# A change to a kernel

A Trainium2 kernel in raw Bass. Each change is traced through the code before it is run; then its result is given, and at the end why.

## The inputs

The reference program's inputs, by name, type and shape:

~~~text
x: float32 [8, 56, 256]
ctx_2048: float32 [8, 1500, 256]
mask_BxS2_ff1: float32 [8, 1500]
L0_xattn_Wq: float32 [256, 2048]
L0_xattn_Wk: float32 [256, 512]
L0_xattn_Wv: float32 [256, 512]
L0_xattn_Wo: float32 [2048, 256]
L0_xattn_q_norm_w: float32 [128]
L0_xattn_k_norm_w: float32 [128]
L0_ffn_gate_w: float32 [256, 8]
L0_ffn_w_gate: float32 [8, 256, 176]
L0_ffn_w_up: float32 [8, 256, 176]
L0_ffn_w_down: float32 [8, 176, 256]
L0_ffn_sw_gate: float32 [256, 352]
L0_ffn_sw_up: float32 [256, 352]
L0_ffn_sw_down: float32 [352, 256]
L1_xattn_Wq: float32 [256, 256]
L1_xattn_bq: float32 [256]
L1_xattn_Wk: float32 [256, 256]
L1_xattn_bk: float32 [256]
L1_xattn_Wv: float32 [256, 256]
L1_xattn_bv: float32 [256]
L1_xattn_Wqf: float32 [64, 16]
L1_xattn_Wkf: float32 [64, 16]
L1_xattn_Wo: float32 [256, 256]
L1_xattn_bo: float32 [256]
L1_ffn_router_weight: float32 [8, 256]
L1_ffn_gate_up_proj: float32 [8, 352, 256]
L1_ffn_down_proj: float32 [8, 256, 176]
L1_ffn_sh_gate_w: float32 [704, 256]
L1_ffn_sh_up_w: float32 [704, 256]
L1_ffn_sh_down_w: float32 [256, 704]
L1_ffn_shared_gate_w: float32 [1, 256]
~~~

## The kernel

This version passes the check below. Parts that the changes do not touch are left out, as marked.

~~~python
from contextlib import ExitStack
import concourse.bass as bass
from concourse import mybir
F32 = mybir.dt.float32
F32R = mybir.dt.float32r
ALU = mybir.AluOpType
ACT = mybir.ActivationFunctionType
AX = mybir.AxisListType.X
B = 8
S = 56
D = 256
DC = D // 128
NTOK = B * S
TT = 4
TP = NTOK // TT
# ... lines 16 to 21 left out
NH = 16
HD = 128
G = 4
HG = NH // G
# ... lines 26 to 28 left out
NJ = NH * S // TP
HE = 16
FD = 64
FEAT = NH * FD
# ... lines 33 to 39 left out
RING = 6
GROUP = RING // 2
# ... lines 42 to 44 left out
def wait(eng, sem, value):
    if isinstance(value, int) and value <= 0:
        return
    eng.wait_ge(sem, value)
# ... lines 49 to 68 left out
def mm3(nc, out, w_hi, w_lo, x_hi, x_lo, start, stop):
    nc.tensor.matmul(out, w_lo, x_hi, start=start, stop=False, skip_group_check=True)
    nc.tensor.matmul(out, w_hi, x_lo, start=False, stop=False, skip_group_check=True)
    return nc.tensor.matmul(out, w_hi, x_hi, start=False, stop=stop, skip_group_check=True)
def layernorm_transposed(nc, name, x, xnT, ident, halves=None):
    with ExitStack() as ctx:
        p = Phase(nc, ctx, name)
        stats = p.sb("stats", [TP, TT, 6])
        mv = p.sb("mv", [TP, TT, 2])
        var = p.sb("var", [TP, TT])
        rstd = p.sb("rstd", [TP, TT])
        tmp = p.sb("tmp", [TP, TT])
        xn = p.sb("xn", [TP, TT, D])
# ... lines 82 to 85 left out
        newton, xn_done, turned_done, copied = (p.sem(s) for s in ("newton", "xn_done", "turned_done", "copied"))
# ... lines 87 to 89 left out
        def _(dve):
# ... lines 91 to 93 left out
            for t in range(TT):
                dve.wait_ge(stats_done, t + 1)
                nc.vector.bn_aggr(mv[:, t, :], stats[:, t, :]).then_inc(mv_done, 1)
            dve.wait_ge(mv_done, TT)
            nc.vector.tensor_scalar(var[:], mv[:, :, 1], LN_EPS, None, ALU.add).then_inc(var_done, 1)
            dve.wait_ge(guess_done, 2)
            nc.vector.tensor_tensor(tmp[:], rstd[:], rstd[:], ALU.mult).then_inc(newton, 1)
            dve.wait_ge(newton, 1)
            nc.vector.tensor_tensor(tmp[:], tmp[:], var[:], ALU.mult).then_inc(newton, 1)
            dve.wait_ge(newton, 2)
            nc.vector.tensor_scalar(tmp[:], tmp[:], -0.5, 1.5, ALU.mult, ALU.add).then_inc(newton, 1)
            dve.wait_ge(newton, 3)
            nc.vector.tensor_tensor(rstd[:], rstd[:], tmp[:], ALU.mult).then_inc(newton, 1)
            dve.wait_ge(newton, 4)
            for t in range(TT):
                nc.vector.tensor_scalar(xn[:, t, :], x[:, t, :], mv[:, t, 0:1], rstd[:, t:t + 1],
                                        ALU.subtract, ALU.mult).then_inc(xn_done, 1)
            for c in range(DC):
                dve.wait_ge(turned_done, c + 1)
                nc.vector.tensor_copy(xnT[:, c, :], turned[:, c, 0:NTOK]).then_inc(copied, 1)
            if halves:
                for c in range(DC):
                    dve.wait_ge(hi_done, c + 1)
                    nc.vector.tensor_tensor(halves[1][:, c, :], xnT[:, c, :], halves[0][:, c, :].bitcast(F32),
                                            ALU.subtract).then_inc(copied, 1)
            dve.wait_ge(copied, 2 * DC if halves else DC)
        @block.scalar
        def _(act):
            nc.scalar.preload_act_table_set(LN_EXP)
            act.wait_ge(var_done, 2)
            nc.scalar.activation(rstd[:], var[:], ACT.Ln, bias=eps[0:TP, 0:1]).then_inc(guess_done, 1)
            act.wait_ge(guess_done, 1)
            nc.scalar.activation(rstd[:], rstd[:], ACT.Exp, scale=-0.5, bias=eps[0:TP, 0:1]).then_inc(guess_done, 1)
            if halves:
                for c in range(DC):
                    act.wait_ge(copied, c + 1)
                    nc.scalar.activation(halves[0][:, c, :], xnT[:, c, :], ACT.Copy).then_inc(hi_done, 1)
        @block.tensor
        def _(pe):
            for c in range(DC):
                for t in range(TT):
                    if c == 0:
                        pe.wait_ge(xn_done, t + 1)
                    last = nc.tensor.transpose(turned[:, c, t * TP:(t + 1) * TP],
                                               xn[:, t, c * 128:(c + 1) * 128], ident[0:TP, 0:TP])
                last.then_inc(turned_done, 1)
def sums_and_queries(nc, kv, qT, raw, ct, wk0, wv0, a, ident):
    with ExitStack() as ctx:
# ... lines 142 to 152 left out
        vs = p.sb("vs", [KP, RING, NH, RV])
# ... lines 154 to 156 left out
        zeros = p.sb("zeros", [KP, NH, 1])
        x = p.sb("x", [TP, TT, D])
        xn = p.sb("xn", [TP, TT, D])
        stats = p.sb("stats", [TP, TT, 6])
        mv = p.sb("mv", [TP, TT, 2])
        var = p.sb("var", [TP, TT])
        rstd = p.sb("rstd", [TP, TT])
        guess = p.sb("guess", [TP, TT])
        xnT = [p.sb(f"xnT{i}", [128, DC, NTOK], F32R) for i in range(2)]
        raw_q = p.sb("raw_q", [128, DC, 2 * HD])
        wq = [p.sb(f"wq{i}", [128, DC, 2 * HD], F32R) for i in range(2)]
        raw_a = p.sb("raw_a", [128, 2, DC, G * HD])
# ... lines 169 to 171 left out
        work = p.sb("work", [128, 2, NTOK])
        sq = [p.sb(f"sq{i}", [128, 2, NTOK], F32R) for i in range(2)]
# ... lines 174 to 177 left out
        proj = p.ps("proj", [128, 512])
        mean = p.ps("mean", [128, 512])
        w_loaded, w_hi, w_lo = p.sem("w_loaded"), p.sem("w_hi"), p.sem("w_lo")
        const_loaded, fmap_set, f_loaded, f_hi_done, f_split, m_loaded, set0, zeros_set = (p.sem(s) for s in (
            "const_loaded", "fmap_set", "f_loaded", "f_hi_done", "f_split", "m_loaded", "set0", "zeros_set"))
        loaded = [p.sem(f"loaded{c}") for c in range(KC)]
        t_hi, t_lo, k_done, ks_hi, ks_lo = (p.sem(s) for s in ("t_hi", "t_lo", "k_done", "ks_hi", "ks_lo"))
        v_done, v_set, v_mask = (p.sem(s) for s in ("v_done", "v_set", "v_mask"))
        feat_done, kp_low, kp_high, sums_done = (p.sem(s) for s in ("feat_done", "kp_low", "kp_high", "sums_done"))
        kv_taken, kv_turned, tmp_done, kv_done = (p.sem(s) for s in ("kv_taken", "kv_turned", "tmp_done", "kv_done"))
        x_loaded, stats_done, mv_done, var_done, guess_done, newton, xn_done, turned_done, x_hi, x_lo = (
            p.sem(s) for s in ("x_loaded", "stats_done", "mv_done", "var_done", "guess_done", "newton", "xn_done",
                               "turned_done", "x_hi", "x_lo"))
        a_loaded, a_hi, a_lo = (p.sem(s) for s in ("a_loaded", "a_hi", "a_lo"))
        q_loaded, q_hi, q_lo, nw_loaded, nw_done = (p.sem(s) for s in (
            "q_loaded", "q_hi", "q_lo", "nw_loaded", "nw_done"))
        proj_done, proj_free, sq_done, sq_hi, sq_lo, mean_done, mean_free, rs_done = (p.sem(s) for s in (
# ... lines 195 to 201 stand in the diff
            return slice(n, n + 1) if isinstance(n, int) else bass.ds(n, 1)
        def chunks(i, last):
            for c in range(KC):
# ... lines 205 to 216 stand in the diff
                step(i, False, False)
            step(B - 1, False, True)
        @block.sync
        def _(sp):
            def load(i, c):
                wait(sp, t_lo, (i - 1) * KC + c + 1)
                src = a["ctxT"][one(context(i)), :, c * CH:(c + 1) * CH]
                sp.dma_start(raw[:, c], src.rearrange("a (k p) n -> p (a k) n", p=128)).then_inc(loaded[c], 16)
            def load_heads(pair):
                wait(sp, q_lo, pair)
                y = bass.ds(pair * 2 * HD, 2 * HD) if not isinstance(pair, int) else \
                    slice(pair * 2 * HD, (pair + 1) * 2 * HD)
                sp.dma_start(raw_q[:], a["wq0"][:, y].rearrange("(c p) n -> p c n", p=128)).then_inc(q_loaded, 16)
            load(0, 0)
            sp.dma_start(raw_w[:, 0], a["wk1"].rearrange("(c p) n -> p c n", p=128)).then_inc(w_loaded, 16)
            sp.dma_start(raw_w[:, 1], a["wv1"].rearrange("(c p) n -> p c n", p=128)).then_inc(w_loaded, 16)
            sp.dma_start(bk[:], a["bk1"]).then_inc(const_loaded, 16)
# ... lines 234 to 245 left out
            for n, name in enumerate(("wk0", "wv0")):
                sp.dma_start(raw_a[:, n], a[name].rearrange("(c p) n -> p c n", p=128)).then_inc(a_loaded, 16)
# ... lines 248 to 255 left out
        def _(pe):
# ... lines 257 to 284 left out
            def add(i, g):
                n = i * KT + (g + 1) * GROUP
# ... lines 287 to 292 left out
                for t in range(g * GROUP, (g + 1) * GROUP):
# ... lines 294 to 298 left out
                                                    start=(t == 0 and r == 0), stop=(t == KT - 1 and r == 3),
                                                    skip_group_check=True)
                last.then_inc(sums_done, 1)
            def turn(i):
                wait(pe, kv_taken, 4 * (i + 1))
                for n in range(2):
                    last = nc.tensor.transpose(sums[:, 1, n * 128:(n + 1) * 128], sums_sb[:, n * 128:(n + 1) * 128],
                                               ident[:])
                last.then_inc(kv_turned, 1)
            def turn_x():
                for c, bank in enumerate((proj, mean)):
                    for t in range(TT):
                        if c == 0:
                            pe.wait_ge(xn_done, t + 1)
                        last = nc.tensor.transpose(bank[:, t * TP:(t + 1) * TP], xn[:, t, c * 128:(c + 1) * 128],
                                                   ident[0:TP, 0:TP])
                    last.then_inc(turned_done, 1)
# ... lines 316 to 321 stand in the diff
                               c == 0, c == DC - 1)
                last.then_inc(proj_done, 1)
            def mean_square(h, k):
                wait(pe, sq_lo, h + 1)
                wait(pe, mean_free, h + 1)
                for half in (1, 0):
                    last = nc.tensor.matmul(mean[:, 0:NTOK], mean_mat[:], sq[half][:, k, :],
                                            start=(half == 1), stop=(half == 0))
                last.then_inc(mean_done, 1)
            def step(i, first, last):
                for c, to_project, _ in chunks(i, last):
                    for n in range(TPC):
# ... lines 334 to 354 stand in the diff
            pe.wait_ge(f_split, 1)
            pe.wait_ge(set0, 5)
            run_peeled(pe, step)
            add(B - 1, NG - 1)
            turn(B - 1)
        @block.scalar
        def _(act):
            def split(i, c):
                wait(act, loaded[c], 16 * (i + 1))
                wait(act, v_done, (i - 1) * KT + TPC * (c + 1))
                nc.scalar.activation(ct[0][:, c], raw[:, c], ACT.Copy).then_inc(t_hi, 1)
            def keys(i, c, m):
                wait(act, k_done, 2 * (i * KC + c) + m + 1)
                wait(act, feat_done, 2 * ((i - 1) * KT + TPC * (c + 1)))
                for h in range(2):
                    y = slice(64 * h, 64 * (h + 1))
                    nc.scalar.activation(ks[0:64, c, 2 * m + h, :], keys_ps[y, 0:CH], ACT.Identity,
                                         bias=bk[y, m:m + 1]).then_inc(ks_hi, 1)
            def take_sums(i):
                wait(act, sums_done, NG * (i + 1))
                wait(act, kv_turned, i)
                for j in range(4):
                    y = slice(32 * j, 32 * j + RV)
                    nc.scalar.activation(sums_sb[y, :], sums[y, 0, :], ACT.Copy).then_inc(kv_taken, 1)
            def split_heads(pair):
                wait(act, q_loaded, 16 * (pair + 1))
                wait(act, proj_done, 2 * pair)
                nc.scalar.activation(wq[0][:], raw_q[:], ACT.Copy).then_inc(q_hi, 1)
            def square(h, k):
                wait(act, proj_done, h + 1)
                nc.scalar.activation(work[:, k, :], proj[:, 0:NTOK], ACT.Square, bias=zero[:, 0:1]).then_inc(sq_done, 1)
            def root(h, k):
                wait(act, mean_done, h + 1)
                nc.scalar.activation(work[:, k, :], mean[:, 0:NTOK], ACT.Ln, bias=eps[:, 0:1]).then_inc(mean_free, 1)
                wait(act, mean_free, h + 2)
                nc.scalar.activation(work[:, k, :], work[:, k, :], ACT.Exp, scale=-0.5, bias=zero[:, 0:1])\
                    .then_inc(rs_done, 1)
            def step(i, first, last):
                for c, to_project, to_split in chunks(i, last):
                    for n in range(TPC):
                        t = c * TPC + n
                        if t % GROUP == 0:
                            wait(act, sums_done, NG * i + t // GROUP - 1)
# ... lines 398 to 424 stand in the diff
            act.wait_ge(w_loaded, 32)
            for n, w in enumerate((wk, wv)):
                nc.scalar.activation(w[0][:], raw_w[:, n], ACT.Copy).then_inc(w_hi, 1)
            act.wait_ge(set0, 5)
            act.wait_ge(var_done, 1)
            nc.scalar.activation(rstd[:], var[:], ACT.Ln, bias=zero[0:TP, 0:1]).then_inc(guess_done, 1)
            act.wait_ge(guess_done, 1)
            nc.scalar.activation(rstd[:], rstd[:], ACT.Exp, scale=-0.5, bias=zero[0:TP, 0:1]).then_inc(guess_done, 1)
            act.wait_ge(f_loaded, 16 * 8)
            nc.scalar.activation(f2[:, 0, :], fmap[:], ACT.Copy).then_inc(f_hi_done, 1)
            act.wait_ge(const_loaded, 32)
            for m in range(DC):
                keys(0, 0, m)
            split(0, 1)
            run_peeled(act, step)
            take_sums(B - 1)
            act.wait_ge(kv_taken, 4 * B)
        @block.vector
        def _(dve):
            def keys(i, c, m):
                for h in range(2):
                    y = slice(64 * h, 64 * (h + 1))
                    wait(dve, ks_hi, 4 * (i * KC + c) + 2 * m + h + 1)
                    nc.vector.scalar_tensor_tensor(ks[64:128, c, 2 * m + h, :], keys_ps[y, 0:CH],
                                                   bk[y, m:m + 1], ks[0:64, c, 2 * m + h, :].bitcast(F32),
                                                   ALU.add, ALU.subtract).then_inc(ks_lo, 1)
            def read_blocks(i):
# ... lines 452 to 454 left out
                for n in range(2):
                    r = slice(64 * n, 64 * (n + 1))
                    nc.vector.tensor_tensor(tmp[r], bv[r, :, n, :], src[r, :, HE:RV].to_broadcast([64, NP, HE]),
                                            ALU.mult).then_inc(tmp_done, 1)
# ... lines 459 to 466 left out
            def normalise(h, k):
                wait(dve, rs_done, h + 1)
                to = qT[:, one(h), :].rearrange("p a n -> p (a n)")
                nc.vector.scalar_tensor_tensor(to, proj[:, 0:NTOK], nw[:, 2:3], work[:, k, :],
                                               ALU.mult, ALU.mult).then_inc(proj_free, 1)
            def sharpen():
                dve.wait_ge(guess_done, 2)
                nc.vector.tensor_tensor(guess[:], rstd[:], rstd[:], ALU.mult).then_inc(newton, 1)
                dve.wait_ge(newton, 1)
                nc.vector.tensor_tensor(guess[:], guess[:], var[:], ALU.mult).then_inc(newton, 1)
                dve.wait_ge(newton, 2)
                nc.vector.tensor_scalar(guess[:], guess[:], -0.5, 1.5, ALU.mult, ALU.add).then_inc(newton, 1)
                dve.wait_ge(newton, 3)
                nc.vector.tensor_tensor(rstd[:], rstd[:], guess[:], ALU.mult).then_inc(newton, 1)
                dve.wait_ge(newton, 4)
            def step(i, first, last):
                for c, to_project, to_split in chunks(i, last):
                    for n in range(TPC):
                        t = c * TPC + n
                        m = i * KT + t
                        if t % GROUP == 0:
                            wait(dve, sums_done, NG * i + t // GROUP - 1)
                        wait(dve, v_done, m + 1)
                        nc.vector.tensor_scalar(vs[:, t % RING, :, 0:HE],
                                                vals_ps[0:KP, t % 2, 0:D].rearrange("p (h e) -> p h e", e=HE),
                                                masks[:, one(context(i) * KT + t), 0], None, ALU.mult).then_inc(v_set, 1)
                        wait(dve, feat_done, 2 * m + 2)
                        nc.vector.tensor_scalar(kp[:, t % RING, 512:1024], feat[0:KP, 1, :], 0.0, None,
# ... lines 495 to 517 stand in the diff
                            dve.wait_ge(nw_done, 1)
            nc.vector.memset(sums_sb[:], 0.0).then_inc(set0, 1)
            nc.vector.memset(zero[:], 0.0).then_inc(set0, 1)
            nc.vector.memset(eps[:], RMS_EPS).then_inc(set0, 1)
            nc.vector.memset(mean_mat[:].bitcast(F32), 1.0 / HD).then_inc(set0, 1)
            nc.vector.memset(f2[64:128, 1, :].bitcast(F32), 0.0).then_inc(set0, 1)
            dve.wait_ge(x_loaded, 16)
            for t in range(TT):
                nc.vector.bn_stats(stats[:, t, :], x[:, t, :]).then_inc(stats_done, 1)
            for t in range(TT):
                dve.wait_ge(stats_done, t + 1)
                nc.vector.bn_aggr(mv[:, t, :], stats[:, t, :]).then_inc(mv_done, 1)
            dve.wait_ge(mv_done, TT)
            nc.vector.tensor_scalar(var[:], mv[:, :, 1], LN_EPS, None, ALU.add).then_inc(var_done, 1)
            for n, w in enumerate((wk, wv)):
                dve.wait_ge(w_hi, n + 1)
                nc.vector.tensor_tensor(w[1][:], raw_w[:, n], w[0][:].bitcast(F32), ALU.subtract).then_inc(w_lo, 1)
            dve.wait_ge(f_hi_done, 1)
            nc.vector.tensor_tensor(f2[0:64, 1, :], fmap[0:64, :], f2[0:64, 0, :].bitcast(F32),
                                    ALU.subtract).then_inc(f_split, 1)
# ... lines 538 to 545 left out
            dve.wait_ge(proj_free, NH + 1)
        @block.gpsimd
        def _(pool):
            def split(i, c):
                wait(pool, t_hi, i * KC + c + 1)
                nc.gpsimd.tensor_tensor(ct[1][:, c], raw[:, c], ct[0][:, c].bitcast(F32), ALU.subtract).then_inc(t_lo, 1)
            def split_heads(pair):
                wait(pool, q_hi, pair + 1)
                nc.gpsimd.tensor_tensor(wq[1][:], raw_q[:], wq[0][:].bitcast(F32), ALU.subtract).then_inc(q_lo, 1)
            def split_square(h, k):
                wait(pool, sq_hi, h + 1)
                nc.gpsimd.tensor_tensor(sq[1][:, k, :], work[:, k, :], sq[0][:, k, :].bitcast(F32),
                                        ALU.subtract).then_inc(sq_lo, 1)
            def step(i, first, last):
                for c, _, to_split in chunks(i, last):
                    for n in range(TPC):
                        t = c * TPC + n
                        if t % GROUP == 0:
                            wait(pool, sums_done, NG * i + t // GROUP - 1)
# ... lines 565 to 583 stand in the diff
            nc.gpsimd.memset(zeros[:], 0.0).then_inc(zeros_set, 1)
            pool.wait_ge(zeros_set, 1)
            split(0, 1)
            run_peeled(pool, step)
            pool.wait_ge(a_lo, 2)
def softmax_attention(nc, qT, rz, ctx_dram, ctxT_dram, wk, wv, raw_t, ct, ident):
    with ExitStack() as ctx:
        p = Phase(nc, ctx, "att")
        raw_n = p.sb("raw_n", [KP, 2, KT // 2, D])
        cn = [p.sb(f"cn{i}", [KP, KT, D], F32R) for i in range(2)]
        q = [p.sb(f"q{i}", [128, NH, S], F32R) for i in range(2)]
        work = p.sb("work", [128, 2, CH])
        sq = [p.sb(f"sq{i}", [128, 2, CH], F32R) for i in range(2)]
        mean_mat = p.sb("mean_mat", [128, 128], F32R)
        k = [p.sb(f"k{i}", [128, 2, SK], F32R) for i in range(2)]
        pr = p.sb("pr", [TP, 4, SK])
        mn = p.sb("mn", [TP, 4, KC])
# ... lines 601 to 606 left out
        proj = p.ps("proj", [128, 2, 512])
        mean = p.ps("mean", [128, 512])
# ... lines 609 to 651 left out
        def _(pe):
            def key_step(b, u, part, i):
                n = (2 * b + u) * NS + i
                c, g = i // 2, 2 * u + i % 2
                if part == 0:
# ... lines 657 to 659 left out
                    for d in range(DC):
                        last = mm3(nc, proj[:, i % 2, 0:CH], wk[0][:, d, g * HD:(g + 1) * HD],
                                   wk[1][:, d, g * HD:(g + 1) * HD], ct[0][:, c, d, :], ct[1][:, c, d, :], d == 0, d == DC - 1)
                    last.then_inc(proj_done, 1)
                else:
# ... lines 665 to 668 left out
                    for half in (1, 0):
                        last = nc.tensor.matmul(mean[:, 0:CH], mean_mat[:], sq[half][:, i % 2, :],
                                                start=(half == 1), stop=(half == 0))
                    last.then_inc(mean_done, 1)
            def output(b, u, ahead=NS):
# ... lines 674 to 676 left out
                for gi in range(2):
                    w = slice((2 * u + gi) * HD, (2 * u + gi + 1) * HD)
                    x = slice(gi * QG, (gi + 1) * QG)
                    for i in range(DC):
                        last = mm3(nc, mean[:, x], wv[0][:, i, w], wv[1][:, i, w],
# ... lines 682 to 728 left out
            def batch(b, first, last):
                scores(b, 0)
                unit(b, 0, (b, 1), None if first else (b - 1, 1))
# ... lines 732 to 742 left out
        def _(act):
            def split_t(b, n):
# ... lines 745 to 747 left out
                nc.scalar.activation(ct[0][:, c, d, :], raw_t[:, c, d, :], ACT.Copy).then_inc(t_hi, 1)
            def key_step(b, u, part, i):
                n = (2 * b + u) * NS + i
                if part == 0:
                    wait(act, proj_done, n + 1)
                    wait(act, k_lo, n - 1)
                    nc.scalar.activation(work[:, i % 2, :], proj[:, i % 2, 0:CH], ACT.Square,
                                         bias=eps[:, 1:2]).then_inc(sq_done, 1)
                else:
                    wait(act, mean_done, n + 1)
                    nc.scalar.activation(work[:, i % 2, :], mean[:, 0:CH], ACT.Ln, bias=eps[:, 0:1]).then_inc(ln_done, 1)
# ... lines 759 to 770 left out
            def unit(b, u, keys, pieces):
                if keys:
                    key_step(*keys, *SEQ[0])
                for t in range(KT):
                    wait(act, ring_full, (2 * b + u) * NR + NSC + t + 1)
                    wait(act, pv_done, (2 * b + u) * KT + t - 2)
                    nc.scalar.activation(pT[0][:, t % 3, :], ring[0:KP, t % 3, 0:QU], ACT.Copy).then_inc(pT_hi, 1)
# ... lines 778 to 781 left out
                    if pieces is not None and t in SPLIT_AT:
# ... lines 783 to 785 left out
                for i in range(DC):
                    nc.scalar.activation(cs[0][:, i, :], csum[:, i, 0:QU], ACT.Copy).then_inc(cs_hi, 1)
# ... lines 788 to 801 left out
        def _(dve):
            def split_t(b, n):
                wait(dve, t_hi, (b - 1) * PIECES + n + 1)
                x = (slice(None), n // DC, n % DC)
                nc.vector.tensor_tensor(ct[1][x], raw_t[x], ct[0][x].bitcast(F32), ALU.subtract).then_inc(t_lo, 1)
# ... lines 807 to 811 left out
            def split_q(b, half):
                wait(dve, ring_full, (2 * b - 1) * NR + NSC)
                for y in (slice(0, NH // 2), slice(NH // 2, NH)):
                    src = qT[:, y, bass.ds(b * S, S)] if not isinstance(b, int) else qT[:, y, b * S:(b + 1) * S]
                    if half == 0:
                        nc.vector.tensor_scalar(q[0][:, y], src, 1.0, None, ALU.mult).then_inc(q_hi, 1)
                    else:
                        wait(dve, q_hi, 2 * (b + 1))
                        nc.vector.tensor_tensor(q[1][:, y], src, q[0][:, y].bitcast(F32), ALU.subtract).then_inc(q_lo, 1)
            def key_step(b, u, part, i):
# ... lines 822 to 827 left out
                else:
                    wait(dve, rs_done, n + 1)
                    nc.vector.tensor_tensor(work[:, i % 2, :], proj[:, i % 2, 0:CH], work[:, i % 2, :],
                                            ALU.mult).then_inc(k_full, 1)
# ... lines 832 to 835 left out
            def split_sums(b, u):
                for i in range(DC):
                    wait(dve, cs_hi, (2 * b + u) * DC + i + 1)
                    nc.vector.tensor_tensor(cs[1][:, i, :], csum[:, i, 0:QU], cs[0][:, i, :].bitcast(F32),
                                            ALU.subtract).then_inc(cs_lo, 1)
            def output(b, u):
                wait(dve, out_full, 2 * b + u + 1)
                x = bass.ds(b * S, S) if not isinstance(b, int) else slice(b * S, (b + 1) * S)
                nc.vector.tensor_scalar(qT[:, 8 * u:8 * u + 8, x],
                                        mean[:, 0:QU].rearrange("p (h t) -> p h t", t=S), 1.0, None,
                                        ALU.mult).then_inc(out_free, 1)
            def scores(b, u, before):
                for j in range(4):
                    for c in range(KC):
# ... lines 850 to 854 left out
                        nc.vector.tensor_scalar(pr[:, j, c * CH:(c + 1) * CH], ring[0:TP, c, 0:CH], -1.0, 3.0e38,
                                                ALU.mult, ALU.min, accum_out=mn[:, j, c:c + 1]).then_inc(ring_free, 1)
# ... lines 857 to 860 left out
            def unit(b, u, keys, pieces, before):
                if keys:
                    key_step(*keys, *SEQ[0])
                for t in range(KT):
                    wait(dve, pT_hi, (2 * b + u) * KT + t + 1)
                    nc.vector.tensor_tensor(pT[1][:, t % 3, :], ring[0:KP, t % 3, 0:QU],
                                            pT[0][:, t % 3, :].bitcast(F32), ALU.subtract).then_inc(ring_free, 1)
# ... lines 868 to 871 left out
                    if pieces is not None and t in SPLIT_AT:
# ... lines 873 to 886 left out
            def batch(b, first, last):
                before = None if first else (b - 1, 1)
# ... lines 889 to 910 left out
        def _(pool):
            def key_step(b, u, part, i):
                n = (2 * b + u) * NS + i
                c, gi = i // 2, i % 2
                if part == 0:
                    wait(pool, sq_hi, n + 1)
                    nc.gpsimd.tensor_tensor(sq[1][:, i % 2, :], work[:, i % 2, :], sq[0][:, i % 2, :].bitcast(F32),
                                            ALU.subtract).then_inc(sq_lo, 1)
                else:
                    wait(pool, k_hi, n + 1)
                    x = (slice(None), gi, slice(c * CH, (c + 1) * CH))
                    nc.gpsimd.tensor_tensor(k[1][x], work[:, i % 2, :], k[0][x].bitcast(F32),
                                            ALU.subtract).then_inc(k_lo, 1)
            N_AFTER = {11: range(KT)}
            def split_n(b, t):
                half, j = divmod(t, KT // 2)
                wait(pool, n_hi, b * KT + t + 1)
                nc.gpsimd.tensor_tensor(cn[1][:, t, :], raw_n[:, half, j, :], cn[0][:, t, :].bitcast(F32),
                                        ALU.subtract).then_inc(n_lo, 1)
# ... lines 930 to 945 left out
def attention_output(nc, x, x_dram, oT, rz, wo_dram, ident, before, following):
    with ExitStack() as ctx:
        p = Phase(nc, ctx, "wo")
        raw = p.sb("raw", [128, NH, D])
        wo = [p.sb(f"wo{i}", [128, NH, D], F32R) for i in range(2)]
# ... lines 951 to 954 left out
        o = [p.sb(f"o{i}", [128, 2, NH, TP], F32R) for i in range(2)]
# ... lines 956 to 963 left out
        QUARTER = NH // 4
        def heads(i):
# ... lines 966 to 968 left out
        def diagonal(engine, b, half):
            return engine.tensor_tensor(diag[half][:, b % 2], ident[0:TP, None, 0:TP].to_broadcast([TP, NJ, TP]),
                                        rz2[half][:, b * NJ:(b + 1) * NJ].unsqueeze(2).to_broadcast([TP, NJ, TP]),
                                        ALU.mult)
        @block.sync
        def _(sp):
            for i in range(4):
                y = slice(i * QUARTER * HD, (i + 1) * QUARTER * HD)
                sp.dma_start(raw[:, heads(i), :], wo_dram[y, :].rearrange("(h p) n -> p h n", p=128))\
# ... lines 978 to 981 left out
        def _(dve):
# ... lines 983 to 986 left out
            nc.vector.tensor_tensor(rz2[1][:], rz[:], rz_r[:].bitcast(F32), ALU.subtract).then_inc(rz_lo, 1)
            dve.wait_ge(rz_hi, 2)
            def scale(b):
                for i in range(2):
                    dve.wait_ge(spread_done, b + 1)
                    y = oT[:, 8 * i:8 * i + 8, b * S:(b + 1) * S]
                    nc.vector.tensor_tensor(y, y, spread[:, b % 2, i, 0:QU].rearrange("p (h t) -> p h t", t=S),
                                            ALU.mult).then_inc(scaled, 1)
            def split(b):
                dve.wait_ge(o_hi, b + 1)
                nc.vector.tensor_tensor(o[1][:, b // 2 % 2, :, tokens(b)], oT[:, :, b * S:(b + 1) * S],
                                        o[0][:, b // 2 % 2, :, tokens(b)].bitcast(F32), ALU.subtract).then_inc(o_lo, 1)
# ... lines 999 to 1008 left out
            for b in range(B):
                scale(b)
                if b < 4:
                    dve.wait_ge(w_hi, b + 1)
                    nc.vector.tensor_tensor(wo[1][:, heads(b), :], raw[:, heads(b), :],
                                            wo[0][:, heads(b), :].bitcast(F32), ALU.subtract).then_inc(w_lo, 1)
                if b + 2 < B:
                    set_diagonal(b + 2)
                split(b)
# ... lines 1018 to 1035 left out
        def _(act):
            def split_w(i):
                act.wait_ge(loaded[i], 16)
                nc.scalar.activation(wo[0][:, heads(i), :], raw[:, heads(i), :], ACT.Copy).then_inc(w_hi, 1)
            for b in range(B):
# ... lines 1041 to 1045 left out
                nc.scalar.activation(o[0][:, b // 2 % 2, :, tokens(b)], oT[:, :, b * S:(b + 1) * S], ACT.Copy)\
                    .then_inc(o_hi, 1)
        @block.tensor
        def _(pe):
# ... lines 1050 to 1060 left out
            def project(t, i):
                if t == 0:
                    pe.wait_ge(w_lo, i + 1)
                if i == 0:
                    pe.wait_ge(o_lo, 2 * (t + 1))
                    wait(pe, added, t - 1)
                for h in range(NH)[heads(i)]:
                    last = mm3(nc, out[0:TP, t % 2, 0:D], o[0][:, t % 2, h, :], o[1][:, t % 2, h, :],
                               wo[0][:, h, :], wo[1][:, h, :], h == 0, h == NH - 1)
                if i == 3:
                    last.then_inc(out_done, 1)
            steps = iter([(t, i) for t in range(TT) for i in range(4)])
            for b in range(B):
                spread_out(b)
                if b >= 3:
                    for _ in range(2):
                        project(*next(steps))
            for step in steps:
                project(*step)
# ... lines 1080 to 1113 left out
def mixture(nc, name, x, xnT, xn, weights, before, ident, normalise, shared_gate=False):
    with ExitStack() as ctx:
# ... lines 1116 to 1118 left out
        silu = p.sb("silu", [128, 2, NTOK])
        full = p.sb("full", [128, 4, NTOK])
        hid = [p.sb(f"hid{i}", [128, 3, NTOK], F32R) for i in range(2)]
        member = p.sb("member", [LO + E + 1, weights.units], F32R)
        combT = p.sb("combT", [LO + E + 1, NTOK], F32R)
# ... lines 1124 to 1150 left out
        def _(pe):
            pe.wait_ge(weights.router_loaded, 16)
            for t in range(TT):
                for c in range(DC):
                    last = nc.tensor.matmul(scale[0:TP, 0, t * 16:t * 16 + nl], xnT[:, c, t * TP:(t + 1) * TP],
                                            weights.router[:, c, 0:nl], start=(c == 0), stop=(c == DC - 1))
            last.then_inc(lg_done, 1)
            def widen(n):
                pe.wait_ge(w_lo, NW * n + 2)
                wait(pe, hid_done, n - 1)
                for i, out in enumerate((gate, up)):
                    for c in range(DC):
                        w = [half[:, n % 3, i, c, 0:size(n)] for half in wide]
                        last = mm3(nc, out[0:size(n), n % 2, 0:NTOK], *w, xn[0][:, c, :], xn[1][:, c, :],
# ... lines 1165 to 1171 left out
            def spread(n):
# ... lines 1173 to 1176 left out
                nc.tensor.matmul(scale[0:size(n), n % 2, 0:NTOK], member[:, n * 128:n * 128 + size(n)], combT[:],
# ... lines 1178 to 1197 left out
        def _(act):
            def split(n):
                if n == 0:
                    act.wait_ge(weights.loaded, 64)
                wait(act, gates_done, n - 2)
                wait(act, down_done, n - 5)
                y = slice(n * 128, n * 128 + size(n))
                nc.scalar.activation(wide[0][:, n % 3, 0, :, 0:size(n)], weights.gate[:, :, y], ACT.Copy).then_inc(w_hi, 1)
                nc.scalar.activation(wide[0][:, n % 3, 1, :, 0:size(n)], weights.up[:, :, y], ACT.Copy).then_inc(w_hi, 1)
                nc.scalar.activation(wd[0][0:size(n), n % 6], weights.down[0:size(n), n, :], ACT.Copy).then_inc(w_hi, 1)
            split(0)
# ... lines 1209 to 1212 left out
            split(1)
            act.wait_ge(weights.member_done, 3)
            act.wait_ge(halves_set, 2)
            for lo in (0, LO):
                nc.scalar.activation(member[lo:lo + E + 1], weights.member[:], ACT.Copy).then_inc(member_r, 1)
            for n in range(blocks + LAG):
                if n < blocks:
                    act.wait_ge(gates_done, n + 1)
                    wait(act, hid_done, n - 1)
                    nc.scalar.activation(silu[0:size(n), n % 2, :], gate[0:size(n), n % 2, 0:NTOK], ACT.Silu,
                                         bias=zero[0:size(n), 0:1]).then_inc(silu_done, 1)
                if n == 1:
                    act.wait_ge(comb_turned, 1)
                    nc.scalar.activation(combT[0:E + 1], scale[0:E + 1, 1, 0:NTOK], ACT.Copy).then_inc(comb_hi, 1)
                if n >= LAG:
# ... lines 1228 to 1230 left out
                    nc.scalar.activation(hid[0][0:size(m), m % 3, :], full[0:size(m), m % 4, :], ACT.Copy)\
                        .then_inc(hid_hi, 1)
                if n + 2 < blocks:
                    split(n + 2)
        @block.gpsimd
        def _(pool):
            nc.gpsimd.memset(member[:].bitcast(F32), 0.0).then_inc(halves_set, 1)
            nc.gpsimd.memset(combT[:].bitcast(F32), 0.0).then_inc(halves_set, 1)
            for n in range(blocks):
                y = slice(n * 128, n * 128 + size(n))
                for k, (hi, lo, raw) in enumerate((
# ... lines 1242 to 1245 left out
                    nc.gpsimd.tensor_tensor(lo, raw, hi.bitcast(F32), ALU.subtract).then_inc(w_lo, 1)
        @block.vector
        def _(dve):
# ... lines 1249 to 1257 left out
            then(nc.vector.tensor_tensor(prob[:], logit[:, :, 0:E], mx[:].unsqueeze(2).to_broadcast([TP, TT, E]),
                                         ALU.subtract))
# ... lines 1260 to 1262 left out
            then(nc.vector.tensor_tensor(prob[:], prob[:], tot[:].unsqueeze(2).to_broadcast([TP, TT, E]), ALU.mult))
            for t in range(TT):
# ... lines 1265 to 1268 left out
                then(nc.vector.tensor_tensor(same[:, t], same[:, t], before[0:TP], ALU.mult))
# ... lines 1270 to 1272 left out
            then(nc.vector.tensor_tensor(comb[:, :, 0:E], place[:], prob[:], ALU.mult))
            if normalise:
                then(nc.vector.tensor_reduce(tot[:], comb[:, :, 0:E], AX, ALU.add))
                then(nc.vector.reciprocal(tot[:], tot[:]))
                then(nc.vector.tensor_tensor(comb[:, :, 0:E], comb[:, :, 0:E],
                                             tot[:].unsqueeze(2).to_broadcast([TP, TT, E]), ALU.mult))
# ... lines 1279 to 1285 left out
            def hidden(n):
                dve.wait_ge(silu_done, n + 1)
                wait(dve, hid_lo, n - 3)
                nc.vector.tensor_tensor(full[0:size(n), n % 4, :], silu[0:size(n), n % 2, :],
                                        up[0:size(n), n % 2, 0:NTOK], ALU.mult).then_inc(hid_done, 1)
            for n in range(blocks + LAG):
                if n < blocks:
                    hidden(n)
                if n == 1:
                    dve.wait_ge(comb_hi, 1)
                    nc.vector.tensor_tensor(combT[LO:LO + E + 1], scale[0:E + 1, 1, 0:NTOK],
                                            combT[0:E + 1].bitcast(F32), ALU.subtract).then_inc(comb_lo, 1)
                if n >= LAG:
# ... lines 1299 to 1301 left out
                    nc.vector.tensor_tensor(y, y, scale[0:size(m), m % 2, 0:NTOK], ALU.mult).then_inc(scaled, 1)
                    dve.wait_ge(hid_hi, m + 1)
                    nc.vector.tensor_tensor(hid[1][0:size(m), m % 3, :], y, hid[0][0:size(m), m % 3, :].bitcast(F32),
                                            ALU.subtract).then_inc(hid_lo, 1)
# ... lines 1306 to 1310 left out
def linear_readout(nc, x, xnT, kv, wq_dram, bq_dram, wf_dram, wo_dram, bo_dram, ident, following):
    with ExitStack() as ctx:
# ... lines 1313 to 1318 left out
        qT = p.sb("qT", [128, DC, NTOK])
        qf = p.sb("qf", [128, NH // 2, NTOK])
        kvd = p.sb("kvd", [128, B, NP, 2 * RV])
        den = p.sb("den", [S, B, NH])
        att = p.sb("att", [S, B, D])
        attT = p.sb("attT", [128, DC, NTOK])
# ... lines 1325 to 1355 left out
        def _(pe):
            pe.wait_ge(loaded, 32)
            for m in range(DC):
                for c in range(DC):
                    last = nc.tensor.matmul(q_ps[:, m, 0:NTOK], wq[:, c, m * 128:(m + 1) * 128], xnT[:, c, :],
# ... lines 1361 to 1364 left out
            for j in range(NH // 2):
                wait(pe, qf_done, j - 1)
                nc.tensor.matmul(q_ps[:, j % 2, 0:NTOK], fmap[:, j % 4, :], qT[:, j // 4, :],
                                 start=True, stop=True).then_inc(qf_ps, 1)
            def read(b):
                wait(pe, qf_done, NH // 2)
                wait(pe, kvd_done, 2)
                wait(pe, att_done, b - 1)
                for j in range(NH // 2):
# ... lines 1374 to 1396 left out
        def _(act):
            act.wait_ge(set0, 2)
            act.wait_ge(loaded, 32)
            for m in range(DC):
                act.wait_ge(q_done, m + 1)
                nc.scalar.activation(qT[:, m, :], q_ps[:, m, 0:NTOK], ACT.Identity, bias=bq[:, m:m + 1]).then_inc(qT_done, 1)
            for j in range(NH // 2):
                act.wait_ge(qf_ps, j + 1)
                nc.scalar.activation(qf[:, j, :], q_ps[:, j % 2, 0:NTOK], ACT.Relu, bias=zero[:, 0:1]).then_inc(qf_done, 1)
        @block.vector
        def _(dve):
            def divide(b):
                dve.wait_ge(read_done, b + 1)
                o = out_ps[0:S, b % 2, 0:NH * RV].rearrange("p (h n) -> p h n", n=RV)
# ... lines 1411 to 1414 left out
                nc.vector.tensor_tensor(att[:, b, :].rearrange("p (h n) -> p h n", n=HE), o[:, :, 0:HE],
                                        den[:, b, :].unsqueeze(2).to_broadcast([S, NH, HE]), ALU.mult).then_inc(att_done, 1)
# ... lines 1417 to 1419 left out
            for c in range(DC):
                nc.vector.tensor_copy(attT[:, c, :], q_ps[:, c, 0:NTOK]).then_inc(attT_done, 1)
# ... lines 1422 to 1428 left out
def build(nc, a, out):
    with ExitStack() as ctx:
# ... lines 1431 to 1434 left out
        qT = p.sb("qT", [128, NH, NTOK])
# ... lines 1436 to 1450 left out
        xnT = p.sb("xnT", [128, DC, NTOK])
        before = p.sb("before", [128, E, E])
        xn = [p.sb(f"xn{i}", [128, DC, NTOK], F32R) for i in range(2)]
        with ExitStack() as first:
            w0 = Weights(nc, first, "w0", (a["gate0"], a["up0"], a["down0"], a["router0"]), SHARED0, E)
            attention_output(nc, x, a["x"], qT, rz, a["wo0"], ident, before, w0)
            layernorm_transposed(nc, "ln1", x, xnT, ident, xn)
            mixture(nc, "moe0", x, xnT, xn, w0, before, ident, False)
        with ExitStack() as linear:
            w1 = Weights(nc, linear, "w1", (a["gate1"], a["up1"], a["down1"], a["router1"]), SHARED1, E + 1)
            layernorm_transposed(nc, "ln2", x, xnT, ident)
            linear_readout(nc, x, xnT, kv, a["wq1"], a["bq1"], a["wqf"], a["wo1"], a["bo1"], ident, w1)
            layernorm_transposed(nc, "ln3", x, xnT, ident, xn)
            mixture(nc, "moe1", x, xnT, xn, w1, before, ident, True, shared_gate=True)
# ... lines 1465 to 1469 left out
def kernel(**inputs):
# ... lines 1471 to 1478 left out
    arrays = {
        "x": g["x"].reshape(NTOK, D),
# ... lines 1481 to 1483 left out
        "wq0": g["L0_xattn_Wq"], "wk0": g["L0_xattn_Wk"], "wv0": g["L0_xattn_Wv"], "wo0": g["L0_xattn_Wo"],
# ... lines 1485 to 1504 left out
    out = nc.dram_tensor("out", (NTOK, D), F32, kind="ExternalOutput").ap()
# ... lines 1506 to 1508 left out
~~~

## The check

Each version is built for the chip and then run in the instruction-level simulator with its race detector on. The run must end, and the outputs must be finite and agree with the reference within bounds. A version can fail by a data race, a semaphore race, a deadlock, NaN or inf, wrong values, a read of memory that it has not written, or a refusal by the build. The simulator fills memory that was never written with NaN and refuses most reads of bytes that still belong to an earlier tile.

## Change 1, to the kernel above

~~~diff
--- before.py
+++ after.py
@@ -195,7 +195,7 @@
             "proj_done", "proj_free", "sq_done", "sq_hi", "sq_lo", "mean_done", "mean_free", "rs_done"))
         block = ctx.enter_context(nc.Block())
         NG = KT // GROUP
-        SQUARE_AT, MEAN_AT, ROOT_AT = 1, {False: 3, True: 2}, {False: 4, True: 2}
+        SQUARE_AT, MEAN_AT, ROOT_AT = 1, 2, 3
         def context(i):
             return i + 1 if not isinstance(i, int) else (i + 1) % B
         def one(n):
@@ -205,12 +205,8 @@
                 project = (i, c + 1) if c + 1 < KC else (i + 1, 0)
                 split = (i, c + 2) if c + 2 < KC else (i + 1, c + 2 - KC)
                 yield c, None if last and c + 1 >= KC else project, None if last and c + 2 >= KC else split
-        def queries_at(i, first, last, t, after):
-            if first:
-                return []
-            heads = {0: (0, 2 * (i - 1)), 6: (1, 2 * (i - 1) + 1)} if not last else \
-                {3 * n: (n % 2, NH - 4 + n) for n in range(4)}
-            return [heads[t - after]] if t - after in heads else []
+        def queries_at(i, t, after):
+            return [(n, 2 * i + n) for n in range(2) if t - after == 4 + 4 * n]
         def run_peeled(eng, step):
             step(0, True, False)
             with eng.Fori(1, B - 1) as i:
@@ -316,6 +312,7 @@
             def project(h, k, pair):
                 wait(pe, q_lo, pair + 1)
                 wait(pe, proj_free, h + 1)
+                wait(pe, mean_free, h + 1)
                 y = slice(k * HD, (k + 1) * HD)
                 for c in range(DC):
                     last = mm3(nc, proj[:, 0:NTOK], wq[0][:, c, y], wq[1][:, c, y], xnT[0][:, c, :], xnT[1][:, c, :],
@@ -334,21 +331,21 @@
                         t = c * TPC + n
                         values(i, t)
                         features(i, t)
-                        if t % GROUP == 1:
-                            if t > 1:
+                        if t % GROUP == GROUP - 1:
+                            if t >= GROUP:
                                 add(i, t // GROUP - 1)
                             elif not first:
                                 add(i - 1, NG - 1)
                         if n in (0, 2) and to_project is not None:
                             keys(*to_project, n // 2)
-                        if t == 2 and not first:
+                        if t == 4 and not first:
                             turn(i - 1)
-                        if first and t == 4:
+                        if first and t == 1:
                             turn_x()
-                        for k, h in queries_at(i, first, last, t, MEAN_AT[last]):
+                        for k, h in queries_at(i, t, MEAN_AT):
                             mean_square(h, k)
-                        for k, h in queries_at(i, first, last, t, 0):
-                            project(h, k, i - 1 if not last else h // 2)
+                        for k, h in queries_at(i, t, 0):
+                            project(h, k, i)
             pe.wait_ge(w_lo, 2)
             for m in range(DC):
                 keys(0, 0, m)
@@ -398,27 +395,26 @@
                         wait(act, feat_done, 2 * (i * KT + t) + 1)
                         nc.scalar.activation(kp[:, t % RING, 0:512], feat[0:KP, 0, :], ACT.Relu,
                                              bias=zero[0:KP, 0:1]).then_inc(kp_low, 1)
-                        if t == 2 and not first:
+                        if t == 3 and not first:
                             take_sums(i - 1)
                         if n in (0, 2) and to_project is not None:
                             keys(*to_project, n // 2)
-                        for k, h in queries_at(i, first, last, t, SQUARE_AT):
+                        for k, h in queries_at(i, t, SQUARE_AT):
                             square(h, k)
-                        for k, h in queries_at(i, first, last, t, ROOT_AT[last]):
+                        for k, h in queries_at(i, t, ROOT_AT):
                             root(h, k)
-                        if first and t in (5, 6):
-                            act.wait_ge(turned_done, t - 4)
-                            nc.scalar.activation(xnT[0][:, t - 5, :], (proj, mean)[t - 5][:, 0:NTOK], ACT.Copy)\
+                        if n == 1 and to_split is not None:
+                            split(*to_split)
+                        if t == 1:
+                            split_heads(i)
+                        if first and t in (2, 3):
+                            act.wait_ge(turned_done, t - 1)
+                            nc.scalar.activation(xnT[0][:, t - 2, :], (proj, mean)[t - 2][:, 0:NTOK], ACT.Copy)\
                                 .then_inc(x_hi, 1)
-                        if first and t in (9, 10):
+                        if first and t in (6, 10):
                             act.wait_ge(a_loaded, 32)
-                            nc.scalar.activation((wk0, wv0)[t - 9][0][:], raw_a[:, t - 9], ACT.Copy).then_inc(a_hi, 1)
-                        if not last and t == 8:
-                            split_heads(i)
-                        if last and t == 4:
-                            split_heads(i)
-                    if to_split is not None:
-                        split(*to_split)
+                            w = t // 10
+                            nc.scalar.activation((wk0, wv0)[w][0][:], raw_a[:, w], ACT.Copy).then_inc(a_hi, 1)
             nc.scalar.dma_start(x[:], a["x"].rearrange("(t p) d -> p t d", p=TP)).then_inc(x_loaded, 16)
             nc.scalar.preload_act_table_set(LN_EXP)
             split(0, 0)
@@ -495,23 +491,23 @@
                                                 ALU.max).then_inc(kp_high, 1)
                         if n in (0, 2) and to_project is not None:
                             keys(*to_project, n // 2)
-                        if t == 2 and not first:
+                        if t == 4 and not first:
                             read_blocks(i - 1)
-                        for k, h in queries_at(i, first, last, t, SQUARE_AT):
+                        for k, h in queries_at(i, t, SQUARE_AT):
                             round_square(h, k)
-                        for k, h in queries_at(i, first, last, t, ROOT_AT[last]):
+                        for k, h in queries_at(i, t, ROOT_AT):
                             normalise(h, k)
                         if first and t == 0:
                             sharpen()
-                        if first and t < TT:
-                            nc.vector.tensor_scalar(xn[:, t, :], x[:, t, :], mv[:, t, 0:1], rstd[:, t:t + 1],
-                                                    ALU.subtract, ALU.mult).then_inc(xn_done, 1)
-                        if first and t in (5, 6):
-                            dve.wait_ge(x_hi, t - 4)
-                            nc.vector.tensor_tensor(xnT[1][:, t - 5, :], (proj, mean)[t - 5][:, 0:NTOK],
-                                                    xnT[0][:, t - 5, :].bitcast(F32), ALU.subtract)\
-                                .then_inc((proj_free, mean_free)[t - 5], 1)
-                        if first and t == 7:
+                            for y in range(TT):
+                                nc.vector.tensor_scalar(xn[:, y, :], x[:, y, :], mv[:, y, 0:1], rstd[:, y:y + 1],
+                                                        ALU.subtract, ALU.mult).then_inc(xn_done, 1)
+                        if first and t in (2, 3):
+                            dve.wait_ge(x_hi, t - 1)
+                            nc.vector.tensor_tensor(xnT[1][:, t - 2, :], (proj, mean)[t - 2][:, 0:NTOK],
+                                                    xnT[0][:, t - 2, :].bitcast(F32), ALU.subtract)\
+                                .then_inc((proj_free, mean_free)[t - 2], 1)
+                        if first and t == 5:
                             dve.wait_ge(nw_loaded, 32)
                             nc.vector.scalar_tensor_tensor(nw[:, 2:3], nw[:, 0:1], HD ** -0.5, nw[:, 1:2],
                                                            ALU.mult, ALU.mult).then_inc(nw_done, 1)
@@ -565,19 +561,17 @@
                         nc.gpsimd.tensor_tensor(vs[:, t % RING, :, HE:RV],
                                                 masks[:, one(context(i) * KT + t), :].to_broadcast([KP, NH, 1]),
                                                 zeros[:], ALU.add).then_inc(v_mask, 1)
-                        for k, h in queries_at(i, first, last, t, SQUARE_AT):
+                        for k, h in queries_at(i, t, SQUARE_AT):
                             split_square(h, k)
-                        if first and t in (9, 10):
-                            w = (wk0, wv0)[t - 9]
-                            pool.wait_ge(a_hi, t - 8)
-                            nc.gpsimd.tensor_tensor(w[1][:], raw_a[:, t - 9], w[0][:].bitcast(F32),
+                        if n == 1 and to_split is not None:
+                            split(*to_split)
+                        if t == 1:
+                            split_heads(i)
+                        if first and t in (6, 10):
+                            w = t // 10
+                            pool.wait_ge(a_hi, w + 1)
+                            nc.gpsimd.tensor_tensor((wk0, wv0)[w][1][:], raw_a[:, w], (wk0, wv0)[w][0][:].bitcast(F32),
                                                     ALU.subtract).then_inc(a_lo, 1)
-                        if not last and t == 8:
-                            split_heads(i)
-                        if last and t == 4:
-                            split_heads(i)
-                    if to_split is not None:
-                        split(*to_split)
             nc.gpsimd.memset(fmap[:], 0.0).then_inc(fmap_set, 1)
             split(0, 0)
             pool.wait_ge(m_loaded, 16)
~~~

### Trace

1. The hunks in order.
- H1: `SQUARE_AT, MEAN_AT, ROOT_AT` become 1, 2, 3 for every step.
- H2: `queries_at` gives heads `2*i + n` at t = 4 and 8 of every step. Before, they were head `2*(i-1)+n` at t = 0 and 6, with four heads in the last step.
- H3: `project` also waits `mean_free >= h + 1`.
- H4 (PE): `add` moves to `t % GROUP == GROUP - 1`, `turn` to t = 4, `turn_x` to t = 1, and pair becomes `i`.
- H5 (ACT): `take_sums` moves to t = 3, `split` to n = 1, `split_heads` to t = 1, the `xnT[0]` copies to t = 2, 3 and the `wk0`/`wv0` rounding to t = 6, 10.
- H6 (DVE): `read_blocks` moves to t = 4, all four `xn` writes to t = 0, `xnT[1]` to t = 2, 3 and `nw` to t = 5.
- H7 (Pool): the same moves for `split`, `split_heads` and the `wk0`/`wv0` low halves.
KT, KC and TPC are not printed. The old last step used t up to 11, GROUP is 3 and n reaches at least 2, so KT = 12, KC = 3, TPC = 4 and NG = 4 fit and are used below.

2. Head count. Step 0 gives heads 0 and 1, step 3 gives 6 and 7, step 7 gives 14 and 15: sixteen heads, each once. Per step: project at PE t = 4, 8; square at 5, 9; mean at 6, 10; root and normalise at 7, 11. All fit below 12. The final `dve.wait_ge(proj_free, NH + 1)` needs 17, which is 1 from the first `xnT[1]` write plus 16.

3. Is everything that `project(0)` reads written? It reads `wq` pair 0 and both chunks of `xnT`. `wait(pe, q_lo, 1)` covers `wq`: Pool follows `q_hi`. For `xnT`, DVE at t = 2 increments `proj_free` after chunk 0 and at t = 3 `mean_free` after chunk 1, each after `dve.wait_ge(x_hi, t - 1)`. The old wait on `proj_free` alone would leave chunk 1 open. The line added in H3, `wait(pe, mean_free, h + 1)`, closes that. Later, `mean_free` is 1 + h after `root(h-1)`, so project(1) at t = 8 waits for the Ln of ACT t = 7, which needs mean_square(0) of PE t = 6. No cycle.

4. The layernorm part in step 0. DVE t = 0 runs `sharpen`, which ends in `dve.wait_ge(newton, 4)`, and `mv_done` was waited before; so the four `xn` writes have their inputs. PE t = 1 `turn_x` waits `xn_done` 1 to 4, then fills `proj` and `mean`. ACT t = 2 waits `turned_done` 1 and t = 3 waits 2; DVE follows on `x_hi` 1 and 2. ACT may read `mean` while DVE reads `proj`: separate PSUM tensors of 2 KiB, hence separate banks. `turn_x` at PE t = 1 itself waits only on DVE t = 0, so no cycle either.

5. Does the later `add` starve the ring? ACT, DVE and Pool wait `NG*i + t//GROUP - 1` at t = 0, 3, 6, 9.
- t = 0 needs add(i-1, 2), now issued at PE t = 11 of step i-1.
- t = 3 needs add(i-1, 3), at PE t = 2.
- t = 6 needs add(i, 0), at t = 5; t = 9 needs add(i, 1), at t = 8.
Each sits one tile before its waiter. PE's `values` and `features` before it can depend only on earlier tiles' evacuations, since the evacuations of tile t themselves wait on `v_done` and `feat_done` of that tile. In step 0 the waits are 0, 0, 1, 2 with a negative first skipped. The order 0, 1, 2 in the step and 3 at the next t = 2 keeps `sums_done` in sequence; the tail still issues add(B-1, 3).

6. The sums bank. `turn(i-1)` writes `sums[:, 1]` and may clear the bits of a bank shared with `sums[:, 0]`. Is a group open then? add(i-1, 3) is at t = 2, `take_sums` reads at ACT t = 3 after `sums_done >= NG*i`, `turn` at t = 4 waits `kv_taken >= 4*i`, and add(i, 0) starts at t = 5. No group is open across the transpose.

7. Is `read_blocks(i-1)` at DVE t = 4 finished before add(i, 0) writes that bank at PE t = 5? Features(5) can follow the t = 4 evacuation of `feat`, which precedes `read_blocks` on DVE, so that route alone orders nothing. Before the change, features(4) came after DVE t = 3, later than the old `read_blocks`, so an implicit route did exist. The deciding waits of `add`, lines 287 to 292, are left out. Four ring semaphores and a `g == 0` guard would fill them, but that is not shown. This stays an open risk. A wait there on `tmp_done` or `kv_done` would not deadlock, since DVE t = 4 needs nothing from PE t = 5.

8. `split` at n = 1. At t = 5 it is split(i+1, 0), which waits `v_done >= 12i + 4`, that is, values up to t = 3. At t = 9, split(i+1, 1) waits `12i + 8`. At t = 1, split(i, 2) waits `12i`. PE matmuls complete in program order, as the Trainium skill's TensorE page states, so keys of that chunk are finished too. Raw data comes by `loaded[c]`, and SP reloads only after `t_lo`. Keys for chunk c+1 at n = 0 find their split issued one chunk earlier.

9. `split_heads(i)` at t = 1. ACT waits `q_loaded >= 16*(i+1)` and `proj_done >= 2*i`; head 2i-1 was projected at t = 8 of step i-1. Can SP hold back load_heads(i)? It waits `q_lo >= i`, met by step i-1. Were it queued behind load(i+1, 2), that needs `t_lo` 3i+3, from split(i, 2), which both ACT and Pool issue before `split_heads` in the same tile. The SP order itself is left out; only an order with load(i+2, 0) ahead would block, and nothing printed shows one.

10. `work`, `sq`, `proj`, `mean` reuse. square(h) follows `proj_done` of h, whose project waited `proj_free >= h+1`, so normalise(h-1) and (h-2) have read `work`. mean_square(h-2) precedes project(h) on PE, so `sq[..][:, k]` is free. mean_square(h) waits `mean_free >= h+1`, the Ln read of h-1.

11. Remaining places. `nw_done` is waited at DVE t = 5, before the first normalise at t = 7. `w = t // 10` gives 0 at 6 and 1 at 10; Pool waits `a_hi` 1 and 2, and the tail needs `a_lo` 2. `one(h)` and `wait` accept the expression `2*i + n` in the loop as they did `2*(i-1)`. No new operand kinds appear and no buffer grows.

12. Weighing. The schedule is consistent for the first, a middle and the last step, and no wait lacks its producer. The riskiest new access with a printed guard is project(0) reading `xnT` chunk 1 in step 0, closed by `wait(pe, mean_free, h + 1)`. The remaining doubt is the sums bank between `read_blocks` and `add`, a race if the unseen lines carry no explicit wait. The forecast is a pass.

Verdict before the run: it passes the check (chance of passing: 82 in 100).

### Result

The version passed the check. It also gave the right result on a Trainium2 chip.

## Why change 1 passed

A near version failed with a data race:

~~~text
RaceCondition: Single-core race (core 0)
READ(kvs_xnT0) without proper synchronization with prior op WRITE(kvs_xnT0) which is Activation instruction #24, but this READ is only synchronized with Activation instructions through #23.
Prior Instruction I-1824 : ACT Activation wait:S[kvs_turned_done]>=2 out=[dt.float32r@kvs_xnT0_set+448:[[896, 128], [1, 448]]] in=[dt.float32@kvs_mean_set:[[512, 128], [1, 448]], 0, 1, 0] func=ActivationFunctionType.Copy  update:S[kvs_x_hi]++1
[cut]
~~~

From that version to this one:

~~~diff
--- before.py
+++ after.py
@@ -313,4 +313,5 @@
                 wait(pe, q_lo, pair + 1)
                 wait(pe, proj_free, h + 1)
+                wait(pe, mean_free, h + 1)
                 y = slice(k * HD, (k + 1) * HD)
                 for c in range(DC):
~~~

The weakest place is `project(0)` at PE t = 4 of step 0. It reads both chunks of `xnT`, which ACT and DVE now fill at t = 2 and 3 of the same step. DVE increments `(proj_free, mean_free)[t - 2]`: chunk 0 raises `proj_free`, chunk 1 raises `mean_free` after `dve.wait_ge(x_hi, t - 1)` with t = 3.

So `wait(pe, proj_free, h + 1)` at h = 0 covers chunk 0 only. The added `wait(pe, mean_free, h + 1)` is met by the DVE write of `xnT[1]` chunk 1, which itself waited for both ACT copies. It therefore orders both halves of chunk 1 before the matmuls.

The near version lacks only that line. Its message names the prior write: the Activation waiting `kvs_turned_done>=2`, reading `kvs_mean`, writing `kvs_xnT0` at offset 448, which is chunk 1. The reader is not named; likely it is the c = 1 matmul of `project(0)`. Its Activation order reaches #23, one short of #24.

Before the change the first step projected nothing, since `queries_at` returned `[]`; the first projection came a step later. The deciding rule is in the code and the message: a wait covers only what precedes the increment that meets it. The near version on a chip: not run.

The trace in hindsight. The forecast was right. Step 3 decided it: it named chunk 1 and the closing wait.

Step 5 is false in "the waits are 0, 0, 1, 2": for i = 0, `NG * i + t // GROUP - 1` at t = 0, 3, 6, 9 gives -1, 0, 1, 2, so two waits are skipped. The conclusion stands.

KT, KC and TPC in step 1 were inferred. Step 5 on `features`, step 7 on the bank of `sums` and lines 287 to 292, and step 9 on the SP order rested on left-out lines. The pass shows no race or block there in the simulator; which line orders `read_blocks` before `add` remains unseen.

To carry over. When a consumer is moved closer to producers that signal each chunk on a different semaphore, check that its waits cover every chunk it reads, at the value its first trip uses.
